# A change to a kernel

A Trainium2 kernel in Tile for eight cores. Each change is traced through the code before it is run; then its result is given, and at the end why.

## The inputs

From the reference program:

~~~python
kernel_name = 'mk_xattn_ffn_d1_seqx_r4_da4cec'
~~~

The reference program's inputs, by name, type and shape, before any split over the cores:

~~~text
x: bfloat16 [16, 100, 256]
ctx_1024: bfloat16 [16, 361, 256]
L0_xattn_Wq: bfloat16 [256, 256]
L0_xattn_bq: bfloat16 [256]
L0_xattn_Wk: bfloat16 [256, 256]
L0_xattn_bk: bfloat16 [256]
L0_xattn_Wv: bfloat16 [256, 256]
L0_xattn_bv: bfloat16 [256]
L0_xattn_Wo: bfloat16 [256, 256]
L0_xattn_bo: bfloat16 [256]
L0_ffn_gate_w: bfloat16 [32, 256]
L0_ffn_gate_bias: bfloat16 [32]
L0_ffn_w_gate: bfloat16 [32, 128, 256]
L0_ffn_w_up: bfloat16 [32, 128, 256]
L0_ffn_w_down: bfloat16 [32, 256, 128]
L0_ffn_sh_gate: bfloat16 [256, 256]
L0_ffn_sh_up: bfloat16 [256, 256]
L0_ffn_sh_down: bfloat16 [256, 256]
~~~

## The kernel

This version passes the check below. Lines that stand in the diff are not repeated here, as marked.

~~~python
import concourse.bass as bass
import concourse.tile as tile
from concourse import mybir
from concourse.libnrt import get_dma_mask_from_physical, logical_to_physical_core_id
F32 = mybir.dt.float32
BF = mybir.dt.bfloat16
FH = mybir.dt.float16
ACT = mybir.ActivationFunctionType
# ... lines 9 to 14 stand in the diff
def input_shard_spec():
    eight = ("core_a", "core_b", "hbm")
    return {
        "x": (eight, None, None),
        "ctx_1024": (eight, None, None),
        "L0_ffn_w_gate": (eight, None, None),
        "L0_ffn_w_up": (eight, None, None),
        "L0_ffn_w_down": (eight, None, None),
    }
def kernel(tc, ins, outs):
    nc = tc.nc
    out = outs[0]
    V, S, G, PE, SP = nc.vector, nc.scalar, nc.gpsimd, nc.tensor, nc.sync
    with tc.tile_pool(name="cst", bufs=1) as cst, \
            tc.tile_pool(name="wk", bufs=2) as wk, \
# ... lines 30 to 91 stand in the diff
        for j in range(4):
            V.memset(one[32 * j:32 * j + 16, 0:1], 1.0)
# ... lines 94 to 139 stand in the diff
                    PE.matmul(ps[:, 200 * m:200 * m + 200], wkk[:, c, 128 * m:128 * m + 128], ctT[:, c, :],
                              start=c == 0, stop=c == 1)
            for p in range(2):
# ... lines 143 to 160 stand in the diff
                    PE.matmul(ps[:, T * m:T * m + T], wq[:, c, 128 * m:128 * m + 128], xnT[b][:, c, :],
                              start=c == 0, stop=c == 1)
            for p in range(2):
# ... lines 164 to 379 stand in the diff
            V.tensor_tensor(out=ob[b][:].rearrange("t (h c) -> t c h", c=2),
# ... lines 381 to 409 stand in the diff
~~~

## The check

Each version is built for the chip and then run in the instruction-level simulator with its race detector on. The run must end, and the outputs must be finite and agree with the reference within bounds. A version can fail by a data race, a semaphore race, a deadlock, NaN or inf, wrong values, a read of memory that it has not written, or a refusal by the build. The simulator fills memory that was never written with NaN and refuses most reads of bytes that still belong to an earlier tile. Tile gives a tile its slot at its first write; tiles of one tag take their slots in the order in which the code first writes them, while other ready work may be reordered; a deadlock over slots is found when the kernel is built.

## Change 1, to the kernel above

~~~diff
--- before.py
+++ after.py
@@ -9,6 +9,7 @@
 ALU = mybir.AluOpType
 AX = mybir.AxisListType
 ALL = [list(range(8))]
+ENG = mybir.EngineType
 NEG = -1e30
 T = 100
 NE = 4
@@ -30,62 +31,55 @@
             tc.tile_pool(name="ex", bufs=9) as exp_, \
             tc.tile_pool(name="psA", bufs=4, space=bass.MemoryType.PSUM) as psA, \
             tc.tile_pool(name="psB", bufs=2, space=bass.MemoryType.PSUM) as psB, \
-            tc.tile_pool(name="psY", bufs=2, space=bass.MemoryType.PSUM) as psY:
+            tc.tile_pool(name="psY", bufs=2, space=bass.MemoryType.PSUM) as psY, \
+            tc.manual_schedule(engines={ENG.PE, ENG.DVE, ENG.Activation, ENG.Pool, ENG.SP}):
         def bank(pool, dt=F32):
             return pool.tile([128, 512 if dt == F32 else 1024], dt, name="bank")
-        xt = cst.tile([T, 2, 256], BF, name="xt")
-        SP.dma_start(out=xt[:], in_=ins["x"][:, :, :].rearrange("b t d -> t b d"))
-        cx = cst.tile([T, 2, 256], BF, name="cx")
-        S.dma_start(out=cx[:], in_=ins["ctx_1024"][:, 0:T, :].rearrange("b t d -> t b d"))
-        def square(name, eng, src, rows="(c p) n -> p c n"):
-            t = cst.tile([128, 2, 256], BF, name=name)
-            eng.dma_start(out=t[:], in_=ins[src][:, :].rearrange(rows, **({"p": 128} if "p) n" in rows else {})))
+        steps = []
+        def at(t, fn, *args):
+            steps.append((t, len(steps), fn, args))
+        def load(eng, name, shape, src):
+            t = cst.tile(shape, BF, name=name)
+            eng.dma_start(out=t[:], in_=src)
             return t
-        wkk = square("wkk", SP, "L0_xattn_Wk")
-        wng = cst.tile([128, NE, 256], BF, name="wng")
-        S.dma_start(out=wng[:], in_=ins["L0_ffn_w_gate"][:, :, :].rearrange("e i h -> i e h"))
-        wq = square("wq", SP, "L0_xattn_Wq")
-        wnu = cst.tile([128, NE, 256], BF, name="wnu")
-        S.dma_start(out=wnu[:], in_=ins["L0_ffn_w_up"][:, :, :].rearrange("e i h -> i e h"))
-        wnd = cst.tile([128, NE, 2, 128], BF, name="wnd")
-        SP.dma_start(out=wnd[:], in_=ins["L0_ffn_w_down"][:, :, :].rearrange("e (p c) i -> p e c i", c=2))
+        W = {n: ins["L0_" + n] for n in ("xattn_Wq", "xattn_Wk", "xattn_Wv", "xattn_Wo", "xattn_bq", "xattn_bk",
+                                         "xattn_bv", "xattn_bo", "ffn_gate_w", "ffn_gate_bias", "ffn_w_gate",
+                                         "ffn_w_up", "ffn_w_down", "ffn_sh_gate", "ffn_sh_up", "ffn_sh_down")}
         bqk = cst.tile([128, 2, 2], BF, name="bqk")
-        SP.dma_start(out=bqk[:, :, 0], in_=ins["L0_xattn_bq"][:].rearrange("(c p) -> p c", p=128))
-        SP.dma_start(out=bqk[:, :, 1], in_=ins["L0_xattn_bk"][:].rearrange("(c p) -> p c", p=128))
-        wv = square("wv", SP, "L0_xattn_Wv")
-        bvb = cst.tile([T, 256], BF, name="bvb")
-        SP.dma_start(out=bvb[:], in_=ins["L0_xattn_bv"][:].unsqueeze(0).to_broadcast([T, 256]))
-        wo = square("wo", SP, "L0_xattn_Wo")
-        bob = cst.tile([T, 256], BF, name="bob")
-        SP.dma_start(out=bob[:], in_=ins["L0_xattn_bo"][:].unsqueeze(0).to_broadcast([T, 256]))
-        gwn = cst.tile([32, 256], BF, name="gwn")
-        SP.dma_start(out=gwn[:], in_=ins["L0_ffn_gate_w"][:, :])
-        gbb = cst.tile([T, 32], BF, name="gbb")
-        SP.dma_start(out=gbb[:], in_=ins["L0_ffn_gate_bias"][:].unsqueeze(0).to_broadcast([T, 32]))
-        sng = cst.tile([128, 2, 256], BF, name="sng")
-        SP.dma_start(out=sng[:], in_=ins["L0_ffn_sh_gate"][:, :].rearrange("(s i) h -> i s h", i=128))
-        snu = cst.tile([128, 2, 256], BF, name="snu")
-        SP.dma_start(out=snu[:], in_=ins["L0_ffn_sh_up"][:, :].rearrange("(s i) h -> i s h", i=128))
-        snd = cst.tile([128, 2, 256], BF, name="snd")
-        SP.dma_start(out=snd[:], in_=ins["L0_ffn_sh_down"][:, :].rearrange("(p c) i -> p c i", c=2))
+        xt = load(SP, "xt", [T, 2, 256], ins["x"][:, :, :].rearrange("b t d -> t b d"))
+        cx = load(S, "cx", [T, 2, 256], ins["ctx_1024"][:, 0:T, :].rearrange("b t d -> t b d"))
+        wkk = load(SP, "wkk", [128, 2, 256], W["xattn_Wk"][:, :].rearrange("(c p) n -> p c n", p=128))
+        wng = load(S, "wng", [128, NE, 256], W["ffn_w_gate"][:, :, :].rearrange("e i h -> i e h"))
+        G.dma_start(out=bqk[:, :, 0], in_=W["xattn_bq"][:].rearrange("(c p) -> p c", p=128))
+        G.dma_start(out=bqk[:, :, 1], in_=W["xattn_bk"][:].rearrange("(c p) -> p c", p=128))
+        wnu = load(SP, "wnu", [128, NE, 256], W["ffn_w_up"][:, :, :].rearrange("e i h -> i e h"))
+        wnd = load(SP, "wnd", [128, NE, 2, 128], W["ffn_w_down"][:, :, :].rearrange("e (p c) i -> p e c i", c=2))
+        wq = load(SP, "wq", [128, 2, 256], W["xattn_Wq"][:, :].rearrange("(c p) n -> p c n", p=128))
+        wv = load(SP, "wv", [128, 2, 256], W["xattn_Wv"][:, :].rearrange("(c p) n -> p c n", p=128))
+        bvb = load(SP, "bvb", [T, 256], W["xattn_bv"][:].unsqueeze(0).to_broadcast([T, 256]))
+        wo = load(SP, "wo", [128, 2, 256], W["xattn_Wo"][:, :].rearrange("(c p) n -> p c n", p=128))
+        bob = load(SP, "bob", [T, 256], W["xattn_bo"][:].unsqueeze(0).to_broadcast([T, 256]))
+        gwn = load(SP, "gwn", [32, 256], W["ffn_gate_w"][:, :])
+        gbb = load(SP, "gbb", [T, 32], W["ffn_gate_bias"][:].unsqueeze(0).to_broadcast([T, 32]))
+        sng = load(SP, "sng", [128, 2, 256], W["ffn_sh_gate"][:, :].rearrange("(s i) h -> i s h", i=128))
+        snu = load(SP, "snu", [128, 2, 256], W["ffn_sh_up"][:, :].rearrange("(s i) h -> i s h", i=128))
+        snd = load(SP, "snd", [128, 2, 256], W["ffn_sh_down"][:, :].rearrange("(p c) i -> p c i", c=2))
         idf = cst.tile([128, 128], F32, name="idf")
         V.memset(idf[:], 0.0)
-        half = cst.tile([T, 2], F32, name="half")
-        V.memset(half[:], -0.5)
         mkq = cst.tile([T, T], BF, name="mkq")
         V.memset(mkq[:], 0.0)
         mkk = cst.tile([T, T], BF, name="mkk")
         V.memset(mkk[:], 0.0)
+        half = cst.tile([T, 2], F32, name="half")
+        V.memset(half[:], -0.5)
+        warm = cst.tile([T, 2], F32, name="warm")
+        S.activation(out=warm[:], in_=half[:], func=ACT.Exp)
         G.affine_select(out=idf[:], in_=idf[:], compare_op=ALU.not_equal, fill=1.0, base=0,
                         pattern=[[-1, 128]], channel_multiplier=1)
         G.affine_select(out=mkq[:], in_=mkq[:], compare_op=ALU.is_ge, fill=NEG, base=0,
                         pattern=[[-1, T]], channel_multiplier=1)
         G.affine_select(out=mkk[:], in_=mkk[:], compare_op=ALU.is_ge, fill=NEG, base=0,
                         pattern=[[1, T]], channel_multiplier=-1)
-        idb = cst.tile([128, 128], BF, name="idb")
-        V.tensor_copy(out=idb[:], in_=idf[:])
-        idh = cst.tile([128, 128], FH, name="idh")
-        V.tensor_copy(out=idh[:], in_=idf[:])
         one = cst.tile([128, 2], F32, name="one")
         V.memset(one[:, 0:1], 0.0)
         V.memset(one[:, 1:2], 1.0)
@@ -94,46 +88,56 @@
             V.memset(one[32 * j:32 * j + 16, 1:2], 0.0)
         oneq = cst.tile([128, 2], F32, name="oneq")
         V.tensor_scalar(out=oneq[:], in0=one[:], scalar1=0.25, scalar2=None, op0=ALU.mult)
-        va = cst.tile([T, 2, 16, 17], FH, name="va")
-        V.memset(va[:, :, :, 16:17], 1.0)
         mst = [cst.tile([T, 2, 272], FH, name=f"mst{b}") for b in range(2)]
         cmb = [cst.tile([T, 128], FH, name=f"cmb{b}") for b in range(2)]
         gsp = [cst.tile([T, 12], F32, name=f"gsp{b}") for b in range(2)]
         tog = [cst.tile([T, 8], F32, name=f"tog{b}") for b in range(2)]
-        for b in range(2):
-            V.memset(mst[b][:], 0.0)
-            V.memset(cmb[b][:], 0.0)
-            V.memset(gsp[b][:], -1e30)
+        V.memset(mst[0][:], 0.0)
+        idb = cst.tile([128, 128], BF, name="idb")
+        V.tensor_copy(out=idb[:], in_=idf[:])
+        idh = cst.tile([128, 128], FH, name="idh")
+        V.tensor_copy(out=idh[:], in_=idf[:])
+        va = cst.tile([T, 2, 16, 17], FH, name="va")
         bkf = cst.tile([128, 2, 2], F32, name="bkf")
         bqp = cst.tile([128, 2, 2], F32, name="bqp")
-        def normalise(dst, src):
+        def more_constants():
+            G.memset(va[:, :, :, 16:17], 1.0)
+            G.memset(mst[1][:], 0.0)
+            for b in range(2):
+                G.memset(cmb[b][:], 0.0)
+                G.memset(gsp[b][:], -1e30)
+        def biases():
+            for p in range(2):
+                G.tensor_scalar(out=bkf[:, :, p], in0=bqk[:, :, 1], scalar1=1.0, scalar2=one[:, p:p + 1],
+                                op0=ALU.add, op1=ALU.mult)
+            G.tensor_scalar(out=bkf[:], in0=bkf[:], scalar1=-1.0, scalar2=None, op0=ALU.add)
+            for p in range(2):
+                G.tensor_scalar(out=bqp[:, :, p], in0=bqk[:, :, 0], scalar1=oneq[:, p:p + 1], scalar2=None,
+                                op0=ALU.mult)
+        def normalise(t, dst, src):
             st = wk.tile([T, 6], F32, name="st")
-            V.bn_stats(out=st[:], in_=src)
             mv = wk.tile([T, 2], F32, name="mv")
-            V.bn_aggr(out=mv[:], in_=st[:])
             ve = wk.tile([T, 1], F32, name="ve")
-            V.tensor_scalar(out=ve[:], in0=mv[:, 1:2], scalar1=1e-5, scalar2=None, op0=ALU.add)
             rs = wk.tile([T, 1], F32, name="rs")
-            G.tensor_tensor(out=rs[:], in0=ve[:], in1=half[:, 0:1], op=ALU.pow)
-            V.tensor_scalar(out=dst, in0=src, scalar1=mv[:, 0:1], scalar2=rs[:], op0=ALU.subtract, op1=ALU.mult)
+            at(t, lambda: V.bn_stats(out=st[:], in_=src))
+            at(t + .40, lambda: V.bn_aggr(out=mv[:], in_=st[:]))
+            at(t + .54, lambda: V.tensor_scalar(out=ve[:], in0=mv[:, 1:2], scalar1=1e-5, scalar2=None, op0=ALU.add))
+            at(t + .75, lambda: G.tensor_tensor(out=rs[:], in0=ve[:], in1=half[:, 0:1], op=ALU.pow))
+            at(t + 1.40, lambda: V.tensor_scalar(out=dst, in0=src, scalar1=mv[:, 0:1], scalar2=rs[:],
+                                                 op0=ALU.subtract, op1=ALU.mult))
         xn = cst.tile([T, 2, 256], FH, name="xn")
         xnT = [cst.tile([128, 2, T], FH, name=f"xnT{b}") for b in range(2)]
         qq = [cst.tile([128, 2, 2, T], FH, name=f"qq{b}") for b in range(2)]
         kk = [cst.tile([128, 2, 2, T], FH, name=f"kk{p}") for p in range(2)]
         ctT = cst.tile([128, 2, 200], BF, name="ctT")
-        def keys():
-            for p in range(2):
-                G.tensor_scalar(out=bkf[:, :, p], in0=bqk[:, :, 1], scalar1=1.0, scalar2=one[:, p:p + 1],
-                                op0=ALU.add, op1=ALU.mult)
-                G.tensor_scalar(out=bqp[:, :, p], in0=bqk[:, :, 0], scalar1=oneq[:, p:p + 1], scalar2=None,
-                                op0=ALU.mult)
-            G.tensor_scalar(out=bkf[:], in0=bkf[:], scalar1=-1.0, scalar2=None, op0=ALU.add)
+        def ctx_transposed():
             ps = bank(psB, BF)
             for c in range(2):
                 for b in range(2):
                     PE.transpose(out=ps[:, c * 200 + b * T:c * 200 + (b + 1) * T],
                                  in_=cx[:, b, 128 * c:128 * c + 128], identity=idb[0:T, 0:T])
             S.copy(out=ctT[:].rearrange("p c t -> p (c t)"), in_=ps[:, 0:400])
+        def keys():
             ps = bank(psB)
             for m in range(2):
                 for c in range(2):
@@ -143,18 +147,19 @@
                 for m in range(2):
                     src = ps[:, 200 * m:200 * m + 200]
                     dst = kk[p][:, m].rearrange("p b k -> p (b k)")
-                    if m == 0:
+                    if p == 0:
                         V.tensor_scalar(out=dst, in0=src, scalar1=one[:, p:p + 1], scalar2=bkf[:, m, p:p + 1],
                                         op0=ALU.mult, op1=ALU.add)
                     else:
                         S.activation(out=dst, in_=src, func=ACT.Identity, scale=one[:, p:p + 1],
                                      bias=bkf[:, m, p:p + 1])
-        def queries(b):
+        def x_transposed(b):
             ps = bank(psB, FH)
             for c in range(2):
                 PE.transpose(out=ps[:, T * c:T * c + T], in_=xn[:, b, 128 * c:128 * c + 128],
                              identity=idh[0:T, 0:T])
             V.tensor_copy(out=xnT[b][:].rearrange("p c t -> p (c t)"), in_=ps[:, 0:200])
+        def queries(b):
             ps = bank(psB)
             for m in range(2):
                 for c in range(2):
@@ -164,216 +169,253 @@
                 for m in range(2):
                     src = ps[:, T * m:T * m + T]
                     dst = qq[b][:, p, m, :]
-                    if m == 0:
+                    if p == 0:
                         V.tensor_scalar(out=dst, in0=src, scalar1=oneq[:, p:p + 1], scalar2=bqp[:, m, p:p + 1],
                                         op0=ALU.mult, op1=ALU.add)
                     else:
                         S.activation(out=dst, in_=src, func=ACT.Identity, scale=oneq[:, p:p + 1],
                                      bias=bqp[:, m, p:p + 1])
-        mine = [cst.tile([128, 2, 768], BF, name=f"mine{k}") for k in range(2)]
-        wall = [cst.tile([128, 8, 1536], BF, name=f"wall{k}") for k in range(2)]
+        mine = [cst.tile([128, 768], BF, name=f"mine{k}") for k in range(NE)]
+        wall = [cst.tile([128, 8, 768], BF, name=f"wall{k}") for k in range(NE)]
         wsh = cst.tile([128, 2, 768], BF, name="wsh")
-        def transpose6(dst, g, u, d, eng):
-            ps = bank(psY, BF)
-            for n, src in enumerate((g[:, 0:128], g[:, 128:256], u[:, 0:128], u[:, 128:256], d[0], d[1])):
-                PE.transpose(out=ps[:, 128 * n:128 * n + 128], in_=src, identity=idb[:])
-            if eng is S:
-                S.copy(out=dst, in_=ps[:, 0:768])
-            else:
-                V.tensor_copy(out=dst, in_=ps[:, 0:768])
         every = [cst.tile([T, 7, 256], BF, name=f"every{b}") for b in range(2)]
         ob = [cst.tile([T, 256], BF, name=f"ob{b}") for b in range(2)]
-        def send_weights(cc):
-            for k in range(2):
-                for n in range(2):
-                    e = 2 * k + n
-                    transpose6(mine[k][:, n, :], wng[:, e, :], wnu[:, e, :],
-                               (wnd[:, e, 0, :], wnd[:, e, 1, :]), S if n == 0 else V)
-                cc.remote_dma_broadcast_einops(wall[k][:], mine[k][:].rearrange("p n w -> p (n w)"),
-                                               remote_sem=cc.sems[k], repeat="R p f -> S p R f")
-            for k in range(2):
-                cc.wait_inc(cc.sems[k], 16, acquire=[wall[k][:]])
+        def transpose6(t, dst, g, u, d, eng, gap=(0, 0, 0)):
+            box = []
+            def pair(n, two):
+                if not box:
+                    box.append(bank(psY, BF))
+                for i, src in enumerate(two):
+                    PE.transpose(out=box[0][:, 256 * n + 128 * i:256 * n + 128 * i + 128], in_=src, identity=idb[:])
+            def copy():
+                if eng is S:
+                    S.copy(out=dst, in_=box[0][:, 0:768])
+                else:
+                    V.tensor_copy(out=dst, in_=box[0][:, 0:768])
+            at(t + gap[0], pair, 0, (g[:, 0:128], g[:, 128:256]))
+            at(t + gap[1], pair, 1, (u[:, 0:128], u[:, 128:256]))
+            at(t + gap[2], pair, 2, d)
+            at(t + gap[2] + .45, copy)
+        def send(k):
+            cc.remote_dma_broadcast_einops(wall[k][:], mine[k][:], remote_sem=cc.sems[k], repeat="R p f -> S p R f")
         x1 = cst.tile([T, 2, 256], F32, name="x1")
         h32 = cst.tile([T, 2, 256], F32, name="h32")
         hT = cst.tile([128, 2, 2, T], FH, name="hT")
         hTf = cst.tile([128, 2, 2, T], F32, name="hTf")
         xb = cst.tile([T, 2, 256], F32, name="xb")
+        gwT = cst.tile([128, 2, 32], F32, name="gwT")
+        cT = [cst.tile([128, T], FH, name=f"cT{b}") for b in range(2)]
         mq4 = mkq[:].unsqueeze(1).to_broadcast([T, 4, T])
         mk4 = mkk[:].unsqueeze(1).to_broadcast([T, 4, T])
-        def attend(b):
-            for j in range(4):
-                ps = bank(psA)
-                pv = ps[0:T, 0:400].rearrange("q (p c k) -> q p c k", p=2, c=2)
-                PE.matmul(ps[0:T, 0:400].rearrange("q (s k) -> q s k", s=4), idb[0:T, 0:T], mq4,
+        def attend(b, t1, t2, t3):
+            ps1 = [None] * 4
+            ps2 = [None] * 4
+            q2 = wk.tile([128, 2, 2, T], FH, name="q2")
+            pt = wk.tile([T, 4, 400], FH, name="pt")
+            def view(ps):
+                return ps[0:T, 0:400].rearrange("q (p c k) -> q p c k", p=2, c=2)
+            def masks(ps, j, m4):
+                ps[j] = bank(psA)
+                PE.matmul(ps[j][0:T, 0:400].rearrange("q (s k) -> q s k", s=4), idb[0:T, 0:T], m4,
                           start=True, stop=False)
-                r = slice(32 * j, 32 * j + 32)
+            def scores1(p, c):
+                for j in range(4):
+                    r = slice(32 * j, 32 * j + 32)
+                    PE.matmul(view(ps1[j])[:, p, c, :], qq[b][r, p, c, :], kk[p][r, c, b, :],
+                              start=False, stop=p == 1 and c == 1)
+            def rowmax(j):
+                V.tensor_reduce(
+                    out=mst[b][:, :, 0:256].rearrange("q p (c x) -> q p c x", c=2)[:, :, :, 32 * j + 16],
+                    in_=view(ps1[j]), axis=AX.X, op=ALU.max)
+            def maxT():
+                pm = bank(psB)
                 for p in range(2):
                     for c in range(2):
-                        PE.matmul(pv[:, p, c, :], qq[b][r, p, c, :], kk[p][r, c, b, :],
-                                  start=False, stop=p == 1 and c == 1)
-                V.tensor_reduce(
-                    out=mst[b][:, :, 0:256].rearrange("q p (c x) -> q p c x", c=2)[:, :, :, 32 * j + 16],
-                    in_=pv, axis=AX.X, op=ALU.max)
-            if b == 0:
-                project_v()
-            pm = bank(psB)
+                        s = 2 * p + c
+                        PE.matmul(pm[:, T * s:T * s + T],
+                                  mst[b][:, p, 16 * p + 128 * c:16 * p + 128 * c + 128],
+                                  idh[0:T, 0:T], start=True, stop=True)
+                V.tensor_tensor(out=q2[:].rearrange("x p c q -> x (p c q)"),
+                                in0=qq[b][:].rearrange("x p c q -> x (p c q)"), in1=pm[:, 0:400], op=ALU.add)
+            def scores2(p, c):
+                for j in range(4):
+                    r = slice(32 * j, 32 * j + 32)
+                    PE.matmul(view(ps2[j])[:, p, c, :], kk[p][r, c, b, :], q2[r, p, c, :],
+                              start=False, stop=p == 1 and c == 1)
+            def expo(j):
+                S.activation(out=pt[:, j, :], in_=ps2[j][0:T, 0:400], func=ACT.Exp)
+            for j in range(4):
+                at(t1 + .2 * j, masks, ps1, j, mq4)
+                at(t1 + 1.3 + .48 * j, rowmax, j)
+                at(t2 - .9 + .3 * j, masks, ps2, j, mk4)
+                at(t2 + 1.0 + .39 * j, expo, j)
             for p in range(2):
                 for c in range(2):
-                    s = 2 * p + c
-                    PE.matmul(pm[:, T * s:T * s + T], mst[b][:, p, 16 * p + 128 * c:16 * p + 128 * c + 128],
-                              idh[0:T, 0:T], start=True, stop=True)
-            q2 = wk.tile([128, 2, 2, T], FH, name="q2")
-            V.tensor_tensor(out=q2[:].rearrange("x p c q -> x (p c q)"),
-                            in0=qq[b][:].rearrange("x p c q -> x (p c q)"), in1=pm[:, 0:400], op=ALU.add)
-            pt = wk.tile([T, 4, 400], FH, name="pt")
-            for j in range(4):
-                ps = bank(psA)
-                pv = ps[0:T, 0:400].rearrange("q (p c k) -> q p c k", p=2, c=2)
-                PE.matmul(ps[0:T, 0:400].rearrange("q (s k) -> q s k", s=4), idb[0:T, 0:T], mk4,
-                          start=True, stop=False)
-                r = slice(32 * j, 32 * j + 32)
-                for p in range(2):
-                    for c in range(2):
-                        PE.matmul(pv[:, p, c, :], kk[p][r, c, b, :], q2[r, p, c, :],
-                                  start=False, stop=p == 1 and c == 1)
-                S.activation(out=pt[:, j, :], in_=ps[0:T, 0:400], func=ACT.Exp)
-            po = bank(psB)
-            pv = po[0:T, 0:272].rearrange("q (h d) -> q h d", d=17)
-            for j in range(4):
+                    at(t1 + .9 + .05 * (2 * p + c), scores1, p, c)
+                    at(t2 + .75 + .05 * (2 * p + c), scores2, p, c)
+            at(t2, maxT)
+            box = {}
+            rz = wk.tile([T, 16], F32, name="rz")
+            on = wk.tile([T, 256], FH, name="on")
+            oT = wk.tile([128, 2, T], FH, name="oT")
+            def values(j):
+                if j == 0:
+                    box["po"] = bank(psB)
                 for p in range(2):
                     for c in range(2):
                         s, h = 2 * p + c, 8 * c + 2 * j + p
-                        PE.matmul(pv[:, h, :], pt[:, j, T * s:T * s + T], va[:, b, h, :], start=True, stop=True)
-            rz = wk.tile([T, 16], F32, name="rz")
-            V.reciprocal(out=rz[:], in_=pv[:, :, 16])
-            on = wk.tile([T, 256], FH, name="on")
-            V.tensor_tensor(out=on[:].rearrange("q (h d) -> q h d", d=16), in0=pv[:, :, 0:16],
-                            in1=rz[:].unsqueeze(2).to_broadcast([T, 16, 16]), op=ALU.mult)
-            pt_ = bank(psB, FH)
+                        PE.matmul(box["po"][0:T, 17 * h:17 * h + 17], pt[:, j, T * s:T * s + T], va[:, b, h, :],
+                                  start=True, stop=True)
+            def norm_o():
+                pv = box["po"][0:T, 0:272].rearrange("q (h d) -> q h d", d=17)
+                V.reciprocal(out=rz[:], in_=pv[:, :, 16])
+                V.tensor_tensor(out=on[:].rearrange("q (h d) -> q h d", d=16), in0=pv[:, :, 0:16],
+                                in1=rz[:].unsqueeze(2).to_broadcast([T, 16, 16]), op=ALU.mult)
+            def oTs():
+                ps = bank(psB, FH)
+                for c in range(2):
+                    PE.transpose(out=ps[:, T * c:T * c + T], in_=on[:, 128 * c:128 * c + 128],
+                                 identity=idh[0:T, 0:T])
+                V.tensor_copy(out=oT[:].rearrange("p c t -> p (c t)"), in_=ps[:, 0:200])
+            def project_o():
+                pw = bank(psB)
+                for c in range(2):
+                    PE.matmul(pw[0:T, 0:256], oT[:, c, :], wo[:, c, :], start=c == 0, stop=c == 1)
+                V.tensor_tensor(out=x1[:, b, :], in0=pw[0:T, 0:256], in1=xb[:, b, :], op=ALU.add)
+            def hTs():
+                ps = bank(psB)
+                for c in range(2):
+                    PE.transpose(out=ps[:, T * c:T * c + T], in_=h32[:, b, 128 * c:128 * c + 128],
+                                 identity=idf[0:T, 0:T])
+                S.copy(out=hT[:, b].rearrange("x c t -> x (c t)"), in_=ps[:, 0:200])
+                V.tensor_copy(out=hTf[:, b].rearrange("x c t -> x (c t)"), in_=ps[:, 0:200])
+            for j in range(4):
+                at(t2 + 1.5 + .39 * j, values, j)
+            at(t3, norm_o)
+            at(t3 + .75, oTs)
+            at(t3 + 1.2, project_o)
+            normalise(t3 + 1.9, h32[:, b, :], x1[:, b, :])
+            at(t3 + 3.7, hTs)
+            route(b, t3 + 4.4)
+        def project_v(b):
+            G.tensor_tensor(out=xb[:, b, :], in0=xt[:, b, :], in1=bob[:], op=ALU.add)
+            ps = bank(psB)
             for c in range(2):
-                PE.transpose(out=pt_[:, T * c:T * c + T], in_=on[:, 128 * c:128 * c + 128], identity=idh[0:T, 0:T])
-            oT = wk.tile([128, 2, T], FH, name="oT")
-            V.tensor_copy(out=oT[:].rearrange("p c t -> p (c t)"), in_=pt_[:, 0:200])
-            pw = bank(psB)
-            for c in range(2):
-                PE.matmul(pw[0:T, 0:256], oT[:, c, :], wo[:, c, :], start=c == 0, stop=c == 1)
-            V.tensor_tensor(out=x1[:, b, :], in0=pw[0:T, 0:256], in1=xb[:, b, :], op=ALU.add)
-            normalise(h32[:, b, :], x1[:, b, :])
-            ph = bank(psB)
-            for c in range(2):
-                PE.transpose(out=ph[:, T * c:T * c + T], in_=h32[:, b, 128 * c:128 * c + 128],
-                             identity=idf[0:T, 0:T])
-            S.copy(out=hT[:, b].rearrange("x c t -> x (c t)"), in_=ph[:, 0:200])
-            V.tensor_copy(out=hTf[:, b].rearrange("x c t -> x (c t)"), in_=ph[:, 0:200])
-        def project_v():
-            for b in range(2):
-                G.tensor_tensor(out=xb[:, b, :], in0=xt[:, b, :], in1=bob[:], op=ALU.add)
-                ps = bank(psB)
-                for c in range(2):
-                    PE.matmul(ps[0:T, 0:256], ctT[:, c, T * b:T * b + T], wv[:, c, :], start=c == 0, stop=c == 1)
-                V.tensor_tensor(out=va[:, b, :, 0:16], in0=ps[0:T, 0:256].rearrange("k (h d) -> k h d", d=16),
-                                in1=bvb[:].rearrange("k (h d) -> k h d", d=16), op=ALU.add)
-            for s in range(2):
-                transpose6(wsh[:, s, :], sng[:, s, :], snu[:, s, :],
-                           (snd[:, 0, 128 * s:128 * s + 128], snd[:, 1, 128 * s:128 * s + 128]), S if s == 0 else V)
+                PE.matmul(ps[0:T, 0:256], ctT[:, c, T * b:T * b + T], wv[:, c, :], start=c == 0, stop=c == 1)
+            V.tensor_tensor(out=va[:, b, :, 0:16], in0=ps[0:T, 0:256].rearrange("k (h d) -> k h d", d=16),
+                            in1=bvb[:].rearrange("k (h d) -> k h d", d=16), op=ALU.add)
+        def gate_transposed():
             ps = bank(psB, BF)
             for c in range(2):
                 PE.transpose(out=ps[:, 32 * c:32 * c + 32], in_=gwn[:, 128 * c:128 * c + 128],
                              identity=idb[0:32, 0:32])
             V.tensor_copy(out=gwT[:].rearrange("p c e -> p (c e)"), in_=ps[:, 0:64])
-        gwT = cst.tile([128, 2, 32], F32, name="gwT")
-        cT = [cst.tile([128, T], FH, name=f"cT{b}") for b in range(2)]
-        def route(b):
-            pl = bank(psB)
-            for c in range(2):
-                PE.matmul(pl[0:T, 0:32], hTf[:, b, c, :], gwT[:, c, :], start=c == 0, stop=c == 1)
+        def route(b, t):
             ex = wk.tile([T, 32], F32, name="ex")
-            S.activation(out=ex[:], in_=pl[0:T, 0:32], func=ACT.Exp, scale=-1.0)
-            V.tensor_scalar(out=ex[:], in0=ex[:], scalar1=1.0, scalar2=None, op0=ALU.add)
             sc = wk.tile([T, 32], F32, name="sc")
-            V.reciprocal(out=sc[:], in_=ex[:])
             sb = wk.tile([T, 32], F32, name="sb")
-            V.tensor_tensor(out=sb[:], in0=sc[:], in1=gbb[:], op=ALU.add)
             q4 = sb[:].rearrange("t (g m) -> t g m", m=4)
             hl = wk.tile([T, 2, 8, 2], F32, name="hl")
-            V.tensor_tensor(out=hl[:, 0], in0=q4[:, :, 0:2], in1=q4[:, :, 2:4], op=ALU.max)
-            V.tensor_tensor(out=hl[:, 1], in0=q4[:, :, 0:2], in1=q4[:, :, 2:4], op=ALU.min)
             m1 = wk.tile([T, 2, 8], F32, name="m1")
             m2 = wk.tile([T, 8], F32, name="m2")
-            V.tensor_tensor(out=m1[:], in0=hl[:, :, :, 0], in1=hl[:, :, :, 1], op=ALU.max)
-            V.tensor_tensor(out=m2[:], in0=hl[:, 0, :, 0], in1=hl[:, 0, :, 1], op=ALU.min)
-            V.tensor_tensor(out=m2[:], in0=m2[:], in1=m1[:, 1], op=ALU.max)
-            V.tensor_tensor(out=gsp[b][:, 0:8], in0=m1[:, 0], in1=m2[:], op=ALU.add)
-            V.max(out=tog[b][:], in_=gsp[b][:, 0:8])
-            V.memset(tog[b][:, 4:8], -1e30)
             gm = wk.tile([T, 12], F32, name="gm")
-            V.match_replace(out=gm[:], in_to_replace=tog[b][:], in_values=gsp[b][:], imm_value=-2e30)
             ma = wk.tile([T, 32], F32, name="ma")
-            V.scalar_tensor_tensor(out=ma[:].rearrange("t (g m) -> t g m", m=4),
-                                   in0=gm[:, 0:8].unsqueeze(2).to_broadcast([T, 8, 4]), scalar=-1e29,
-                                   in1=q4, op0=ALU.is_le, op1=ALU.mult)
             toe = wk.tile([T, 8], F32, name="toe")
-            V.max(out=toe[:], in_=ma[:])
             mr = wk.tile([T, 32], F32, name="mr")
-            V.match_replace(out=mr[:], in_to_replace=toe[:], in_values=ma[:], imm_value=-1e30)
             w = wk.tile([T, 32], F32, name="w")
             wsum = wk.tile([T, 1], F32, name="wsum")
-            V.scalar_tensor_tensor(out=w[:], in0=mr[:], scalar=-1e29, in1=sc[:],
-                                   op0=ALU.is_le, op1=ALU.mult, accum_out=wsum[:])
-            V.tensor_scalar(out=wsum[:], in0=wsum[:], scalar1=1e-20, scalar2=None, op0=ALU.add)
-            V.reciprocal(out=wsum[:], in_=wsum[:])
-            V.tensor_scalar(out=cmb[b][:, 0:32], in0=w[:], scalar1=wsum[:], scalar2=1.25,
-                            op0=ALU.mult, op1=ALU.mult)
-            ps = bank(psB, FH)
-            PE.transpose(out=ps[:, 0:T], in_=cmb[b][:], identity=idh[0:T, 0:T])
-            V.tensor_copy(out=cT[b][:], in_=ps[:, 0:T])
-        def quad(b, yy, es, wts, first, last):
-            n4 = len(wts)
-            nt = n4 * T
+            def logits():
+                pl = bank(psB)
+                for c in range(2):
+                    PE.matmul(pl[0:T, 0:32], hTf[:, b, c, :], gwT[:, c, :], start=c == 0, stop=c == 1)
+                S.activation(out=ex[:], in_=pl[0:T, 0:32], func=ACT.Exp, scale=-1.0)
+            def transposed():
+                ps = bank(psB, FH)
+                PE.transpose(out=ps[:, 0:T], in_=cmb[b][:], identity=idh[0:T, 0:T])
+                V.tensor_copy(out=cT[b][:], in_=ps[:, 0:T])
+            at(t, logits)
+            chain = (
+                lambda: V.tensor_scalar(out=ex[:], in0=ex[:], scalar1=1.0, scalar2=None, op0=ALU.add),
+                lambda: V.reciprocal(out=sc[:], in_=ex[:]),
+                lambda: V.tensor_tensor(out=sb[:], in0=sc[:], in1=gbb[:], op=ALU.add),
+                lambda: V.tensor_tensor(out=hl[:, 0], in0=q4[:, :, 0:2], in1=q4[:, :, 2:4], op=ALU.max),
+                lambda: V.tensor_tensor(out=hl[:, 1], in0=q4[:, :, 0:2], in1=q4[:, :, 2:4], op=ALU.min),
+                lambda: V.tensor_tensor(out=m1[:], in0=hl[:, :, :, 0], in1=hl[:, :, :, 1], op=ALU.max),
+                lambda: V.tensor_tensor(out=m2[:], in0=hl[:, 0, :, 0], in1=hl[:, 0, :, 1], op=ALU.min),
+                lambda: V.tensor_tensor(out=m2[:], in0=m2[:], in1=m1[:, 1], op=ALU.max),
+                lambda: V.tensor_tensor(out=gsp[b][:, 0:8], in0=m1[:, 0], in1=m2[:], op=ALU.add),
+                lambda: V.max(out=tog[b][:], in_=gsp[b][:, 0:8]),
+                lambda: V.memset(tog[b][:, 4:8], -1e30),
+                lambda: V.match_replace(out=gm[:], in_to_replace=tog[b][:], in_values=gsp[b][:], imm_value=-2e30),
+                lambda: V.scalar_tensor_tensor(out=ma[:].rearrange("t (g m) -> t g m", m=4),
+                                               in0=gm[:, 0:8].unsqueeze(2).to_broadcast([T, 8, 4]), scalar=-1e29,
+                                               in1=q4, op0=ALU.is_le, op1=ALU.mult),
+                lambda: V.max(out=toe[:], in_=ma[:]),
+                lambda: V.match_replace(out=mr[:], in_to_replace=toe[:], in_values=ma[:], imm_value=-1e30),
+                lambda: V.scalar_tensor_tensor(out=w[:], in0=mr[:], scalar=-1e29, in1=sc[:],
+                                               op0=ALU.is_le, op1=ALU.mult, accum_out=wsum[:]),
+                lambda: V.tensor_scalar(out=wsum[:], in0=wsum[:], scalar1=1e-20, scalar2=None, op0=ALU.add),
+                lambda: V.reciprocal(out=wsum[:], in_=wsum[:]),
+                lambda: V.tensor_scalar(out=cmb[b][:, 0:32], in0=w[:], scalar1=wsum[:], scalar2=1.25,
+                                        op0=ALU.mult, op1=ALU.mult),
+            )
+            for i, fn in enumerate(chain):
+                at(t + .75 + .22 * i, fn)
+            at(t + .8 + .22 * len(chain), transposed)
+        yy = [None, None]
+        a1s = {}
+        def weights(n):
+            if n == 0:
+                return None, [wsh[:, s, :] for s in range(2)]
+            k, m = divmod(n - 1, 2)
+            rs = range(4 * m, 4 * m + 4)
+            return [4 * r + k for r in rs], [wall[k][:, r, :] for r in rs]
+        def up(b, n):
+            es, wts = weights(n)
+            nt = len(wts) * T
             pg = bank(psA)
             pu = bank(psA)
-            for n, w_ in enumerate(wts):
-                for o, ps in ((0, pg), (256, pu)):
+            for o, ps in ((0, pg), (256, pu)):
+                for i, w_ in enumerate(wts):
                     for c in range(2):
-                        PE.matmul(ps[:, T * n:T * n + T], w_[:, o + 128 * c:o + 128 * c + 128], hT[:, b, c, :],
+                        PE.matmul(ps[:, T * i:T * i + T], w_[:, o + 128 * c:o + 128 * c + 128], hT[:, b, c, :],
                                   start=c == 0, stop=c == 1)
             th = exp_.tile([128, 400], FH, name="th")
             S.activation(out=th[:, 0:nt], in_=pg[:, 0:nt], func=ACT.Tanh, scale=0.5)
+            us = exp_.tile([128, 400], FH, name="us")
+            S.mul(out=us[:, 0:nt], in_=pu[:, 0:nt], mul=0.5 if es is None else 1.0)
             gs = exp_.tile([128, 400], FH, name="gs")
             V.scalar_tensor_tensor(out=gs[:, 0:nt], in0=th[:, 0:nt], scalar=1.0, in1=pg[:, 0:nt],
                                    op0=ALU.add, op1=ALU.mult)
-            us = exp_.tile([128, 400], FH, name="us")
+            a1 = exp_.tile([128, 400], FH, name="a1")
+            V.tensor_tensor(out=a1[:, 0:nt], in0=gs[:, 0:nt], in1=us[:, 0:nt], op=ALU.mult)
+            a1s[b, n] = a1
+        def scale(b, n):
+            es, wts = weights(n)
+            if es is None:
+                return
+            pc = bank(psB)
+            for i, e in enumerate(es):
+                PE.matmul(pc[:, T * i:T * i + T], idh[:, e:e + 1].to_broadcast([128, 128]), cT[b][:],
+                          start=True, stop=True)
+            cs = exp_.tile([128, 400], FH, name="cs")
+            S.copy(out=cs[:], in_=pc[:, 0:400])
             act = exp_.tile([128, 400], FH, name="act")
-            if es is None:
-                S.mul(out=us[:, 0:nt], in_=pu[:, 0:nt], mul=0.5)
-                V.tensor_tensor(out=act[:, 0:nt], in0=gs[:, 0:nt], in1=us[:, 0:nt], op=ALU.mult)
-            else:
-                S.copy(out=us[:, 0:nt], in_=pu[:, 0:nt])
-                a1 = exp_.tile([128, 400], FH, name="a1")
-                V.tensor_tensor(out=a1[:], in0=gs[:], in1=us[:], op=ALU.mult)
-                pc = bank(psB)
-                for n, e in enumerate(es):
-                    PE.matmul(pc[:, T * n:T * n + T], idh[:, e:e + 1].to_broadcast([128, 128]), cT[b][:],
-                              start=True, stop=True)
-                cs = exp_.tile([128, 400], FH, name="cs")
-                S.copy(out=cs[:], in_=pc[:, 0:400])
-                V.tensor_tensor(out=act[:], in0=a1[:], in1=cs[:], op=ALU.mult)
-            for n, w_ in enumerate(wts):
-                for c in range(2):
-                    PE.matmul(yy[:, T * c:T * c + T], w_[:, 512 + 128 * c:512 + 128 * c + 128],
-                              act[:, T * n:T * n + T], start=first and n == 0 and c == 0,
-                              stop=last and n == n4 - 1 and c == 1)
-        def experts(b):
-            yy = bank(psY)
-            quad(b, yy, None, [wsh[:, s, :] for s in range(2)], True, False)
-            for k in range(2):
-                for m in range(4):
-                    rs = (2 * m, 2 * m + 1)
-                    quad(b, yy, [4 * r + 2 * k + n for r in rs for n in range(2)],
-                         [wall[k][:, r, 768 * n:768 * n + 768] for r in rs for n in range(2)],
-                         False, k == 1 and m == 3)
+            V.tensor_tensor(out=act[:], in0=a1s[b, n][:], in1=cs[:], op=ALU.mult)
+            a1s[b, n] = act
+        def down(b, n):
+            es, wts = weights(n)
+            if n == 0:
+                yy[b] = bank(psY)
+            act = a1s[b, n]
+            for i, w_ in enumerate(wts):
+                for c in range(2):
+                    PE.matmul(yy[b][:, T * c:T * c + T], w_[:, 512 + 128 * c:512 + 128 * c + 128],
+                              act[:, T * i:T * i + T], start=n == 0 and i == 0 and c == 0,
+                              stop=n == 8 and i == 3 and c == 1)
+        def finish(b):
             yT = wk.tile([128, 2, T], FH, name="yT")
-            V.tensor_copy(out=yT[:].rearrange("p c t -> p (c t)"), in_=yy[:, 0:200])
+            V.tensor_copy(out=yT[:].rearrange("p c t -> p (c t)"), in_=yy[b][:, 0:200])
             ps = bank(psB, FH)
             for c in range(2):
                 PE.transpose(out=ps[0:T, 128 * c:128 * c + 128], in_=yT[:, c, :], identity=idh[:])
@@ -381,29 +423,60 @@
                             in0=ps[0:T, 0:256].rearrange("t (c h) -> t c h", c=2),
                             in1=x1[:, b, :].rearrange("t (h c) -> t c h", c=2), op=ALU.add)
         ov = out[:, :, :].rearrange("(r b) t h -> t r b h", r=8)
-        def gather(cc, b):
+        def gather(b):
             for arm in tc.SwitchCoreId([mybir.EngineType.Pool, mybir.EngineType.SP], n=128):
                 rank = arm.logical % 8
                 phys = [logical_to_physical_core_id(arm.logical - rank + r) for r in range(8)]
                 mask = [get_dma_mask_from_physical(phys[r], phys[0]) for r in range(8)]
                 if rank:
-                    cc.remote_dma(every[b][:, rank - 1, :], ob[b][:], remote_sem=cc.sems[2 + b],
+                    cc.remote_dma(every[b][:, rank - 1, :], ob[b][:], remote_sem=cc.sems[NE + b],
                                   pid=phys[0] % 8, routing_id=arm.pa.rid, dma_engine_mask=mask[rank])
                 else:
                     SP.dma_start(out=ov[:, 0, b, :], in_=ob[b][:])
-                    cc.wait_inc(cc.sems[2 + b], sum(bin(m).count("1") for m in mask[1:]), acquire=[every[b][:]])
+                    cc.wait_inc(cc.sems[NE + b], sum(bin(m).count("1") for m in mask[1:]), acquire=[every[b][:]])
                     SP.dma_start(out=ov[:, 1:8, b, :], in_=every[b][:])
-        with tc.collective(replica_groups=ALL, shared_outs=[w[:] for w in wall + every], sems=4) as cc:
-            send_weights(cc)
-            normalise(xn[:, 0, :], xt[:, 0, :])
-            keys()
-            queries(0)
-            normalise(xn[:, 1, :], xt[:, 1, :])
-            queries(1)
-            attend(0)
-            route(0)
-            attend(1)
-            route(1)
-            for b in range(2):
-                experts(b)
-                gather(cc, b)
+        normalise(10.9, xn[:, 0, :], xt[:, 0, :])
+        normalise(11.25, xn[:, 1, :], xt[:, 1, :])
+        at(11.5, ctx_transposed)
+        at(11.0, biases)
+        at(12.5, more_constants)
+        at(12.7, x_transposed, 0)
+        at(12.9, keys)
+        for k in range(NE):
+            transpose6(13.0, mine[k][:], wng[:, k, :], wnu[:, k, :], (wnd[:, k, 0, :], wnd[:, k, 1, :]),
+                       S if k % 2 == 0 else V,
+                       ((0, .95, 1.9), (.1, 1.0, 2.2), (2.6, 2.7, 2.8), (3.2, 3.3, 3.4))[k])
+            at((15.4, 15.7, 16.3, 16.9)[k], send, k)
+        at(13.8, queries, 0)
+        at(13.9, x_transposed, 1)
+        at(15.3, queries, 1)
+        at(16.45, project_v, 0)
+        at(20.9, project_v, 1)
+        for s in range(2):
+            transpose6(19.0 + .7 * s, wsh[:, s, :], sng[:, s, :], snu[:, s, :],
+                       (snd[:, 0, 128 * s:128 * s + 128], snd[:, 1, 128 * s:128 * s + 128]), S if s == 0 else V)
+        at(21.3, gate_transposed)
+        attend(0, 14.3, 17.3, 20.2)
+        attend(1, 18.5, 21.8, 24.7)
+        seq = [(up, 0, 0), (up, 0, 1), (up, 0, 2), (up, 0, 3), (up, 0, 4), (down, 0, 0), (up, 1, 0), (down, 1, 0)]
+        for n in range(1, 5):
+            seq += [(scale, 0, n), (up, 1, n), (down, 0, n)]
+        for n in range(1, 5):
+            seq += [(scale, 1, n), (up, 0, n + 4), (down, 1, n)]
+        for n in range(5, 9):
+            seq += [(scale, 0, n), (up, 1, n), (down, 0, n)]
+        seq += [(finish, 0), (gather, 0), (scale, 1, 5), (scale, 1, 6)]
+        for n in range(5, 9):
+            seq += [(down, 1, n)] + ([(scale, 1, n + 2)] if n < 7 else [])
+        seq += [(finish, 1), (gather, 1)]
+        cost = {up: .82, scale: .2, down: .41, finish: .2, gather: 0}
+        t = 24.0
+        for fn, *args in seq:
+            at(t, fn, *args)
+            t += cost[fn]
+        with tc.collective(replica_groups=ALL, shared_outs=[w[:] for w in wall + every], sems=NE + 2) as cc:
+            for k, (_, _, fn, args) in enumerate(sorted(steps, key=lambda s: s[:2])):
+                fn(*args)
+                if fn is send and args[0] == NE - 1:
+                    for k in range(NE):
+                        cc.wait_inc(cc.sems[k], 16, acquire=[wall[k][:]])
~~~

### Trace

1. The hunks, in order.
 - `ENG` alias added; `tc.manual_schedule(...)` over five engines.
 - `steps`/`at`: work is queued with a time, sorted, then issued. Loads are reordered; `bqk` moves to Pool's queue.
 - Constants reordered; `warm` added; the memsets of `va`, `mst[1]`, `cmb` and `gsp` move to Pool in `more_constants`.
 - `normalise`, keys, queries and x transposes split into steps; V/S split by `p` instead of `m`.
 - `mine` and `wall` become four of width 768; `transpose6` in timed pairs (psY).
 - `attend` timed: psA for ps1/ps2, psB for `po`. `route` timed.
 - `quad` split into `up`/`scale`/`down`; semaphores NE+2 = 6; sorted issue loop.

2. Python closures. `cc` is used in `send` and `gather` but bound by the later `with`; both run only inside it. The lambdas in `normalise` and `route` close over locals of that call. In the issue loop the inner `for k in range(NE)` overwrites the enumerate's `k`, which is not used. `cost` has every function in `seq`.

3. Tiles requested early. Four `st` tiles are requested from a two-slot tag before any write. Would the third evict the first? A slot is taken at the first write: 10.9, 11.25, 22.1, 26.6. The last read of `mv` and `rs` in the first two is at 12.30 and 12.65, so slots are free by 22.1. Request order equals write order. `q2`, `pt`, `ex` and the rest have two requests each.

4. Producers before readers, in sorted time.
 - `xn` 0 at 12.30, transposed at 12.7, queries at 13.8; `xn` 1 at 12.65, 13.9, 15.3.
 - `biases` 11.0 precedes `keys` 12.9 and both queries. `ctx_transposed` 11.5 precedes `keys`.
 - `more_constants` 12.5 writes the ones column of `va`, then project_v at 16.45 and 20.9; values begin at 18.8 and 23.3. `mst[1]` is zeroed long before rowmax(1) at 19.8; `mst[0]` is zeroed by V up front.
 - `xb` 0 at 16.45 precedes project_o 21.4; `xb` 1 at 20.9 precedes 25.9.
 - `gwT` 21.3 precedes logits 24.6. `half` is written before `warm` reads it.

5. The tight ones. hTs(0) is at 20.2+3.7 = 23.9, up(0,0) at 24.0. Five ups cost 4.10, so down(0,0) is at 28.10 and up(1,0) at 28.51; hTs(1) is at 28.4. down(1,0) is at 29.33, scale(0,1) at 29.74; `transposed` for b=0 is at 24.6+.8+4.18 = 29.58. Four rounds of 1.43 put scale(1,1) at 35.46, against 34.08 for `cT[1]`. Every read follows its write by at least 0.1, so float rounding does not matter.

6. psY, two slots. First writes: 13.0, 13.1, 15.6, 16.2; copies: 15.35, 15.65, 16.25, 16.85. The third tile follows the first copy, the fourth the second. Each send is 0.05 after its copy. `wsh` takes 19.0 and 19.7, copied at 19.45 and 20.15; then `yy[0]` and `yy[1]` take both slots, with no later psY request.

7. psA, four slots. ps1 of b=0 fills all four at 14.3 to 14.9; rowmax at 15.6, 16.08, 16.56, 17.04 frees them for ps2 at 16.4, 16.7, 17.0, 17.3. For b=1 the masks are at 18.5, 18.7, 18.9, 19.1, while expo of b=0 is at 18.3, 18.69, 19.08, 19.47. Masks j=2 and j=3 therefore precede their releasing reads in issue order. Is there a cycle? PE stops at 18.9 for expo(2), whose scores2 ended on PE at 18.2; ScalarE before it has only expo(0) and expo(1). PE then does the `wsh` transposes at 19.0 and stops at 19.1 for expo(3). ScalarE has the `wsh` copy at 19.45 ahead of expo(3), and that copy needs only the transposes at 19.0, already passed. No instruction being waited for sits behind the waiter. values(0) at 18.8 needs expo(0) only.

8. Second round: rowmax(1) at 19.8, 20.28, 20.76, 21.24 precedes ps2 at 20.9, 21.2, 21.5, 21.8. expo(1) at 22.8 to 23.97 precedes up(0,0). Each `up` takes two banks and reads both in its own step.

9. psB, two slots. Only `po` spans steps: 18.8 to 20.2 and 23.3 to 24.7. In the first window no other psB tile is asked for. In the second, hTs(0) 23.9 and logits(0) 24.6 take the other slot in turn. Even if logits had to wait for `po`, its reader norm_o at 24.7 needs values through 24.47, ahead of logits on PE, and VectorE holds nothing before it that needs logits.

10. `exp_`, nine slots. Live `a1`: five after five ups, four after down(0,0), five after up(1,0), four after down(1,0); each later round frees one in `scale` before `up` adds one. `act` has at most two live. SBUF is unchanged in the large parts: `wall` is 4·8·768·2 = 49152 bytes per partition against 2·8·1536·2.

11. PSUM accumulation. The Trainium skill says that `first_mm` clears the bits of the whole bank in the written quadrants. In `attend` the mask matmul alone starts the bank, and scores follow with `start=False`; the four row tiles j go to four banks. In `up`, each 100-column group is finished (c=0, c=1) before the next start clears bits. `yy[b]` starts once at n=0, and downs run 0, 1–4, 5–8 for both b; stop falls at n=8, i=3, c=1.

12. Expert numbering. n=1 gives k=0, m=0: ranks 0–3, experts 0, 4, 8, 12; n=8 gives k=3, ranks 4–7, experts 19, 23, 27, 31. `wall[k][:, r]` holds local expert k of rank r, hence 4r+k. Shared `us` keeps 0.5, routed 1.0, as before.

13. Collectives. Each weight semaphore has one broadcast and one `wait_inc(..., 16)`, placed after send(3) and before up(0,1) at 24.82. No send depends on a wait for a peer's weights, whichever engine waits. The result semaphores are NE+b = 4 and 5, inside 6. gather(0) precedes gather(1) on every core.

14. New engine uses. Pool memsets and tensor_scalars touch SBUF only, and the `bqk` DMA is a plain copy, legal from Pool. `gs` has one PSUM input. ScalarE and VectorE share the bank in hTs and `up`; Tile orders same-bank pairs. The body of `manual_schedule` is not printed.

15. No fault was found. The riskiest access is masks j=2 and j=3 of the second attention, issued ahead of the expos that free their banks; it is closed because `at(t2 + .75 + ..., scores2, p, c)` is already past on PE. The forecast is a pass, with residual risk in a deadlock from the fixed order.

Verdict before the run: it passes the check (chance of passing: 82 in 100).

### Result

The version passed the check.

## Why change 1 passed

A near version deadlocked:

~~~text
concourse.bass_interp.DeadlockException: Deadlock detected!
Tile bank_436 (needed by I-437, InstMatmult from kernel.py::219) is waiting for a slot of tag 'bank' (without tag= or offset=, a tile's tag is its name) of pool 'psA' (bufs=4); all of that tag's slots are held by bank_401, bank_414, bank_417, bank_420.
If the tiles on a line above must be live at the same time, raise bufs= for their tag or give some of them another tag.
Core 0, ins I-438, InstMatmult from kernel.py::243 deadlocked waiting for instruction I-437, InstMatmult from kernel.py::219 to start in instruction I-438
[cut]
~~~

From that version to this one:

~~~diff
--- before.py
+++ after.py
@@ -447,5 +447,5 @@
                        S if k % 2 == 0 else V,
                        ((0, .95, 1.9), (.1, 1.0, 2.2), (2.6, 2.7, 2.8), (3.2, 3.3, 3.4))[k])
-            at(15.5 + .4 * k, send, k)
+            at((15.4, 15.7, 16.3, 16.9)[k], send, k)
         at(13.8, queries, 0)
         at(13.9, x_transposed, 1)
@@ -458,5 +458,5 @@
         at(21.3, gate_transposed)
         attend(0, 14.3, 17.3, 20.2)
-        attend(1, 18.1, 21.4, 24.4)
+        attend(1, 18.5, 21.8, 24.7)
         seq = [(up, 0, 0), (up, 0, 1), (up, 0, 2), (up, 0, 3), (up, 0, 4), (down, 0, 0), (up, 1, 0), (down, 1, 0)]
         for n in range(1, 5):
~~~

The easiest place to break is the start of the second attention. The first attention's `ps2` tiles hold all four `psA` slots, and each is freed only by its `expo`. For batch 1, `masks` asks for slots at 18.5, 18.7, 18.9 and 19.1; the batch 0 `expo` steps stand at 18.3, 18.69, 19.08 and 19.47. Two masks are therefore placed before the readers that free their slots. This is safe because the last batch 0 `scores2` is at 17.3 + .75 + .15 = 18.20, so TensorE has issued everything those `expo` steps need. The `wsh` copy at 19.45, ahead of `expo(3)` on ScalarE, needs only TensorE transposes at 19.0, before the mask at 19.1. The line that keeps it is `attend(1, 18.5, 21.8, 24.7)`.

The near version has `attend(1, 18.1, 21.4, 24.4)`. Its first mask comes at 18.1, ahead of the batch 0 `scores2` at 18.15 and 18.20. Those matmuls finish what `expo(0)` reads, and `expo(0)` frees the slot the mask wants. The message shows this: bank_436, needed by I-437, finds all four slots held, and I-438 waits for I-437 to start. Counted from the hunk header, line 219 is the matmul in `masks` and line 243 the one in `scores2`, so I-437 is the mask matmul and I-438 a `scores2` matmul. The other changed line mends a different fault, which the message does not report: `15.5 + .4 * k` put the last send at 16.7, ahead of the copy into `mine[3]` at 16.85.

The rule, from the message and the code, is that in a fixed order an instruction waiting for a slot must not precede, on its own engine, work that the slot's release needs. The build stops there, so nothing reaches a chip.

The trace in hindsight. The forecast was right. Step 7 decided it, by checking that no work needed for the release sits behind the waiting mask; step 15 names the same two masks, and as the line that keeps them safe the one that places `scores2`.

Two wordings in step 7 are false. "ScalarE before it has only expo(0) and expo(1)": earlier ScalarE work also precedes it, such as the `mine[2]` copy at 16.25. "values(0) at 18.8 needs expo(0) only": it also reads `va`, written at 16.45, and takes a `psB` slot. Neither closes a cycle.

Step 5's least gap, 0.1, covers only its listed pairs; the sends in step 6 follow by 0.05.

Step 14 notes the unseen body of `manual_schedule`; steps 6 to 9 rest on its keeping the written order. The pass settles that no slot deadlock arises in this version.

To carry over. When a manual schedule reuses a full tag's slots across two stages, check that every instruction which the releasing reader needs from the engine of the new tile's first write is issued there before that write; the reader itself may come later on another engine if nothing ahead of it waits for that write.
